# A change to a kernel

A Trainium2 kernel in raw Bass. Each change is traced through the code before it is run; then its result is given, and at the end why.

## The inputs

From the reference program:

~~~python
kernel_name = 'mk_flamingo_gated_d2_seqx_r4_af06a6'
~~~

The reference program's inputs, by name, type and shape:

~~~text
x: float32 [2, 1024, 256]
ctx_2048: float32 [2, 77, 512]
mask_BxS2_if0: int32 [2, 77]
g_xattn: float32 [2]
g_ffn: float32 [2]
L0_xattn_W_in: float32 [256, 256]
L0_xattn_b_in: float32 [256]
L0_xattn_g_res: float32 [256]
L0_xattn_g_init: float32 [512]
L0_ffn_Wr: float32 [256, 8]
L0_ffn_br: float32 [8]
L0_ffn_W1: float32 [8, 256, 1024]
L0_ffn_b1: float32 [8, 1024]
L0_ffn_W2: float32 [8, 1024, 256]
L0_ffn_b2: float32 [8, 256]
L1_xattn_w_qkv: float32 [768, 256]
L1_xattn_w_proj: float32 [256, 256]
L1_xattn_b_proj: float32 [256]
L1_ffn_gate_w: float32 [32, 256]
L1_ffn_w1: float32 [32, 256, 192]
L1_ffn_w3: float32 [32, 256, 192]
L1_ffn_w2: float32 [32, 192, 256]
L1_ffn_e_bias: float32 [32]
~~~

## The kernel

This version passes the check below. Parts that the changes do not touch are left out, as marked.

~~~python
from contextlib import ExitStack, contextmanager
import numpy as np
import concourse.bass as bass
from concourse import mybir
F32 = mybir.dt.float32
BF16 = mybir.dt.bfloat16
U32 = mybir.dt.uint32
I32 = mybir.dt.int32
ALU = mybir.AluOpType
ACT = mybir.ActivationFunctionType
AX = mybir.AxisListType
P = 128
B, S, D = 2, 1024, 256
DK = D // P
NTOK = B * S
NTILE = NTOK // P
TPB = S // P
CL, CD = 77, 512
# ... lines 19 to 21 left out
E1, K1, I1 = 32, 4, 192
# ... lines 23 to 26 left out
HEADS, HD = 16, D // 16
# ... lines 28 to 30 left out
MT = 1 + TPB
# ... lines 32 to 45 left out
EARLY = 26
ATT0 = EARLY * W13_BYTES
class Memory:
    pass
class Chain:
    def __init__(self, eng, sem, carrier=None):
        self.eng, self.sem, self.base, self.k, self.it, self.per, self.carrier = eng, sem, 0, 0, None, 0, carrier
    def __call__(self, ins):
        self.k += 1
        ins.then_inc(self.sem, 1)
        at = self.base + self.k
        self.eng.wait_ge(self.sem, at if self.it is None else self.it * self.per + at)
        if self.carrier is not None:
            self.eng.sem_inc(self.carrier, 1)
    @contextmanager
    def turns(self, it, per, times):
        self.base, self.k, self.it, self.per = self.base + self.k, 0, it, per
        yield
        assert self.k == per, (self.k, per)
        self.base, self.k, self.it = self.base + per * times, 0, None
def tile_loop(eng, n, ring, body):
    for j in range(ring + 1):
        body(j, j % ring, j // ring, j == 0, False)
    turns = (n - 2 - ring) // ring
    with eng.Fori(1, 1 + turns) as t:
        for u in range(ring):
# ... lines 72 to 77 stand in the diff
    v.tensor_tensor(tmp[1], stats[:, :, 1], stats[:, :, 4], ALU.subtract)
    ch(v.tensor_tensor(tmp[2], stats[:, :, 2], stats[:, :, 5], ALU.add))
    v.tensor_scalar(mean, tmp[0], 0.5, None, ALU.mult)
    ch(v.tensor_tensor(tmp[3], tmp[1], tmp[1], ALU.mult))
    ch(v.tensor_scalar(tmp[2], tmp[2], 1.0 / n, None, ALU.mult))
    ch(v.scalar_tensor_tensor(var, tmp[3], 0.25, tmp[2], ALU.mult, ALU.add))
    ch(v.tensor_scalar(ve, var, eps, None, ALU.add))
def make_env(nc, ctx, a, out):
    e = Memory()
    e.nc, e.a, e.out = nc, a, out
    def sb(name, shape, dt=F32):
        return ctx.enter_context(nc.sbuf_tensor(name, shape, dt))
    e.used = []
    def new_semaphore(name):
# ... lines 92 to 98 stand in the diff
    e.ident = sb("ident", [P, P])
    e.identb = sb("identb", [P, P], BF16)
    e.earlier = sb("earlier", [P, P], BF16)
    e.onesb = sb("onesb", [P, P], BF16)
    e.iota = sb("iota", [P, P])
    e.iota_p = sb("iota_p", [P, 1])
    e.steps = sb("steps", [P, NTILE])
    e.stats = sb("stats", [P, NTILE, 6])
    e.mean = sb("mean", [P, NTILE])
    e.rstd = sb("rstd", [P, NTILE])
# ... lines 109 to 112 left out
    e.tg = sb("tanh_gates", [P, 4])
    e.ebias = sb("ebias", [P, E1])
# ... lines 115 to 118 left out
    e.xg = sb("xg", [P, RING1, D])
    e.ysb = sb("ysb", [P, RING1, D])
    e.icol = sb("icol", [P, 4, K1], U32)
    e.ps = ctx.enter_context(nc.psum_tensor("ps", [P, 8, HB], F32))
    def dram(name, shape, dt=F32):
        return nc.dram_tensor(name, shape, dt, kind="Internal").ap()
    e.xn = [dram("xn0", [NTOK, D]), dram("xn1", [NTOK, D])]
# ... lines 126 to 128 left out
    def carve(off, shape, dt=F32, base=e.arena):
        n = int(np.prod(shape))
        words = n * (2 if dt == BF16 else 4) // 4
        v = base[:].rearrange("p a b -> p (a b)") if len(base.shape) == 3 else base[:]
        v = v[:, off // 4: off // 4 + words]
        if dt != F32:
            v = v.bitcast(dt)
        if len(shape) == 2:
            v = v.rearrange("p (a b) -> p a b", b=shape[1])
        if len(shape) == 3:
            v = v.rearrange("p (a b c) -> p a b c", b=shape[1], c=shape[2])
        if len(shape) == 4:
            v = v.rearrange("p (a b c d) -> p a b c d", b=shape[1], c=shape[2], d=shape[3])
        return v
    e.carve = carve
    e.w1 = carve(W1_0, [E0, DK, H0])
    e.w2 = carve(W2_0, [E0, HK0, D])
    e.w13 = carve(0, [E1, DK, 2 * I1])
# ... lines 147 to 150 left out
    e.ctx = carve(o, [B, CD])[0:CL]; o += B * CD * 4
    e.b1T = carve(o, [E0 * HK0]); o += E0 * HK0 * 4
    e.wr = carve(o, [DK, E0]); o += DK * E0 * 4
    e.br = carve(o, [E0]); o += E0 * 4
    e.free0 = o
    e.dep = carve(o, [B, D]); o += B * D * 4
    e.plug = carve(o, [NTOK], BF16); o += NTOK * 2
    e.winT = carve(o, [DK, D]); o += DK * D * 4
# ... lines 159 to 161 left out
    e.bproj = carve(o, [D]); o += D * 4
    e.gateT = carve(o, [DK, E1])
    return e
def prepare(e):
    nc, a, ps = e.nc, e.a, e.ps
    sem = e.sem
# ... lines 168 to 198 left out
    turn = []
# ... lines 200 to 212 left out
    with nc.Block() as block:
# ... lines 214 to 262 left out
        def _(pe):
            pe.wait_ge(consts, 1)
            pe.wait_ge(small_in, 16 * (N_SMALL - 1))
            for n, (src, rows, dst, scale) in enumerate(turn):
                if n >= 4:
                    pe.wait_ge(tr_done, n - 3)
                nc.tensor.transpose(ps[:, n % 4, 0:rows], src, e.ident[0:rows, 0:rows]).then_inc(tr_raw, 1)
            pe.wait_ge(lens_ready, 1)
            nc.tensor.matmul(ps[0:CL, 4, 0:B], tri[0:CL, :], lens[0:CL, :], start=True, stop=True).then_inc(bidx_raw, 1)
# ... lines 272 to 274 left out
            for b in range(B):
                pe.wait_ge(at_ready, b + 1)
                for h in range(S // HB):
                    if b == 0:
                        pe.wait_ge(tr_done, len(turn))
# ... lines 280 to 283 left out
        def _(act):
            act.wait_ge(small_in, 16 * (N_SMALL - 1))
            nc.scalar.activation(e.tg[:], g4, ACT.Tanh)
            for n, (src, rows, dst, scale) in enumerate(turn):
                act.wait_ge(tr_raw, n + 1)
                if scale is None:
                    nc.scalar.activation(dst, ps[:, n % 4, 0:rows], ACT.Copy).then_inc(tr_done, 1)
                else:
                    nc.scalar.activation(dst, ps[:, n % 4, 0:rows], ACT.Copy, scale=scale).then_inc(tr_done, 1)
            act.wait_ge(var_ready, 1)
            nc.scalar.activation(e.std[:], e.ve[:], ACT.Sqrt).then_inc(std_ready, 1)
            act.wait_ge(var_ready, 2)
            nc.scalar.activation(e.std[:], e.ve[:], ACT.Sqrt).then_inc(std_ready, 1)
            act.wait_ge(var_ready, 3)
            nc.scalar.activation(cm[0:CL, 6, :], cm[0:CL, 5, :], ACT.Sqrt).then_inc(std_ready, 1)
        @block.vector
        def _(dve):
# ... lines 301 to 313 left out
            v.tensor_scalar(e.ve[:], e.tmp[:, 1, :], RMS_EPS, None, ALU.add).then_inc(var_ready, 1)
# ... lines 315 to 323 left out
            v.tensor_tensor(c[5], c[0], c[6], ALU.add).then_inc(var_ready, 1)
            dve.wait_ge(std_ready, 3)
            ch(v.reciprocal(c[7], c[6]))
            for b in range(B):
                v.scalar_tensor_tensor(u[0:CL, b, :], e.ctx[:, b, 0:D], cm[0:CL, 7, b:b + 1], ginit[0:CL, :], ALU.mult, ALU.mult).then_inc(u_ready, 1)
            v.tensor_copy(lens[0:CL, :], lens_i[0:CL, :]).then_inc(lens_ready, 1)
            dve.wait_ge(bidx_raw, 1)
            ch(v.tensor_scalar(bidx[0:CL, :], ps[0:CL, 4, 0:B], -1.0, None, ALU.add))
            ch(v.tensor_scalar(wrap[0:CL, :], bidx[0:CL, :], 0.0, float(S), ALU.is_lt, ALU.mult))
            ch(v.tensor_tensor(bidx[0:CL, :], bidx[0:CL, :], wrap[0:CL, :], ALU.add))
            for b in range(B):
                dve.wait_ge(dep_raw, b + 1)
                ch(v.tensor_tensor(e.dep[0:CL, b, :], ps[0:CL, 5 + b, 0:D], bin_[0:CL, :], ALU.add))
            dve.wait_ge(consts, 1)
            for b in range(B):
                row = e.plug[0:CL, b * S:(b + 1) * S]
                v.tensor_scalar(at[0:CL, :], iota_t[0:CL, :], bidx[0:CL, b:b + 1], None, ALU.is_equal).then_inc(at_ready, 1)
# ... lines 341 to 343 left out
                count = ps[0:CL, 2:4, :].rearrange("p a b -> p (a b)")
                ch(v.tensor_tensor_scan(count, at[0:CL, :], at[0:CL, :], 0.0, ALU.add, ALU.max))
                ch(v.tensor_scalar(at[0:CL, :], count, -1.0, 0.0, ALU.add, ALU.max))
                ch(v.tensor_scalar(row, at[0:CL, :], float(CL - 1), None, ALU.min))
def depool_mixer(e):
# ... lines 349 to 399 stand in the diff
    wr = (e.wr, e.gateT)[layer]
    nm = f"rt{layer}_"
    xn_ready, xT_raw, xT_ready = sem(nm + "xn_ready"), sem(nm + "xT_raw"), sem(nm + "xT_ready")
    lg_raw, lg_done, step = sem(nm + "lg_raw"), sem(nm + "lg_done"), sem(nm + "step")
    var_ready, std_ready = sem(nm + "var"), sem(nm + "std")
    U = 4
    stored = [sem(nm + f"xn_stored{u}") for u in range(U)]
    xn = e.carve(0, [U, D], base=e.scr)
    xT = e.carve(U * D * 4, [U, DK, P], base=e.scr)
    e.logits = e.carve(2 * U * D * 4, [NTILE, ne], base=e.scr)
    TURNS = NTILE // U
    with nc.Block() as block:
        @block.vector
        def _(dve):
            v = nc.vector
            ch = Chain(dve, step)
            moments(ch, nc, e.stats, D, e.mean[:], e.var[:], e.ve[:], [e.tmp[:, n, :] for n in range(4)], LN_EPS)
            v.engine_nop().then_inc(var_ready, 1)
# ... lines 418 to 452 stand in the diff
                for u in range(U):
                    i = t * U + u
                    sp.wait_ge(xn_ready, i + 1)
                    sp.dma_start(e.xn[layer][bass.ds(i * P, P), :], xn[:, u, :]).then_inc(stored[u], 16)
            for u in range(U):
# ... lines 458 to 475 stand in the diff
    nm = f"ro{layer}_"
    step, act_in, act_out = sem(nm + "step"), sem(nm + "act_in"), sem(nm + "act_out")
    mask_ready, rank_raw, first_ready, first_raw = sem(nm + "mask"), sem(nm + "rank_raw"), sem(nm + "first"), sem(nm + "first_raw")
    pick_ready, pick_used, token_raw = sem(nm + "pick_ready"), sem(nm + "pick_used"), sem(nm + "token_raw")
    pool_step = sem(nm + "pool_step")
    if layer == 0:
        free = [[e.arena, e.free0, TOP]]
    else:
        done = 2 * 4 * D * 4
        ring = RING1 * D * 4
        free = [[e.scr, 0, done], [e.scr, done + NTILE * E1 * 4, NTILE * D * 4], [e.xg, 0, ring], [e.ysb, 0, ring]]
# ... lines 487 to 493 left out
    N = NTILE * ne
# ... lines 495 to 510 left out
    ex = buf([NTILE, K0]); tot = buf([NTILE])
# ... lines 512 to 514 left out
    with nc.Block() as block:
        if layer == 1:
            @block.sync
            def _(sp):
                for x in range(W2_TOP, E1):
                    load_w2(e, sp, x)
        @block.gpsimd
        def _(pool):
            nc.gpsimd.iota(token, pattern=[[P, NTILE], [0, kk]], base=0, channel_multiplier=1, allow_small_or_imprecise_dtypes=True).then_inc(pool_step, 1)
        @block.scalar
        def _(act):
            act.wait_ge(act_in, 1)
            if layer == 0:
                nc.scalar.activation(ex, ex, ACT.Exp).then_inc(act_out, 1)
            else:
                nc.scalar.activation(sig, e.logits, ACT.Exp, scale=-1.0).then_inc(act_out, 1)
        @block.vector
        def _(dve):
# ... lines 533 to 552 left out
            v.tensor_tensor(maskb, maskb if kk > 2 else chosen[:, 0], chosen[:, kk - 1], ALU.add).then_inc(mask_ready, 1)
            if layer == 0:
                v.tensor_tensor(ex, top[:, :, 0:kk], bc(top[:, :, 0], kk), ALU.subtract).then_inc(act_in, 1)
# ... lines 556 to 605 left out
        def _(pe):
            pe.wait_ge(mask_ready, 1)
            m = maskb.rearrange("p i e -> p (i e)")
            nc.tensor.matmul(ps[:, 0, 0:N], e.earlier[:], m, start=True, stop=True).then_inc(rank_raw, 1)
            nc.tensor.matmul(ps[:, 1, 0:N], e.onesb[:], m, start=True, stop=True).then_inc(rank_raw, 1)
            pe.wait_ge(first_ready, 1)
            nc.tensor.transpose(ps[0:1, 2, 0:P], first, e.ident[:]).then_inc(first_raw, 1)
            def pick(q, u, begin, end):
                pe.wait_ge(pick_ready, q + 1)
                ins = nc.tensor.matmul(ps[:, 3, 0:nt], row_is[:, u, :], col_is[:, u, :], start=begin, stop=end)
                ins.then_inc(token_raw if end else pick_used, 1)
            for u in range(W):
                pick(u, u, u == 0, False)
            with pe.Fori(1, NQ // W - 1) as t:
                for u in range(W):
                    pick(t * W + u, u, False, False)
            for q in range(NQ - W, NQ):
                pick(q, q % W, False, q == NQ - 1)
def gather_tiles(e, layer, block, gathered, x_turned):
# ... lines 625 to 628 left out
    def _(pool):
        icol = e.icol[:].rearrange("p a b -> p (a b)")
        def body(j, r, turn, first, last):
            if not (isinstance(j, int) and j < ring):
                pool.wait_ge(x_turned, j + (1 - ring))
            nc.gpsimd.tensor_copy(icol[:, r:r + 1], e.token_u[:, bass.ds(j, 1)]).then_inc(icol_ready, 1)
            pool.wait_ge(icol_ready, j + 1)
            pool.sem_inc(carrier, 1)
            pool.indirect_dma_start(out=e.xg[:, r, :], out_offset=None, in_=e.xn[layer],
                                    in_offset=bass.IndirectOffsetOnAxis(ap=icol[:, r:r + 1], axis=0)).then_inc(gathered[r], 16)
        for j in range(ring):
            body(j, j, 0, j == 0, False)
        turns = (nt - ring) // ring
        with pool.Fori(1, 1 + turns) as t:
            for u in range(ring):
                body(t * ring + u, u, t, False, False)
        for j in range(ring * (1 + turns), nt):
            body(j, j % ring, j // ring, False, False)
def experts0(e):
    nc, ps, sem = e.nc, e.ps, e.sem
    gathered = [sem(f"e0_gathered{r}") for r in range(RING0)]
    x_turned, xT_ready = sem("e0_x_turned"), sem("e0_xT_ready")
# ... lines 651 to 653 left out
    xT = e.carve(0, [DK, P], base=e.scr)
# ... lines 655 to 659 left out
    with nc.Block() as block:
        gather_tiles(e, 0, block, gathered, x_turned)
        @block.tensor
        def _(pe):
# ... lines 664 to 669 left out
            def down(j):
                ex = pe.value_load(e.expert[0:1, bass.ds(j, 1)], min_val=0, max_val=E0 - 1)
# ... lines 672 to 677 left out
            def body(j, r, turn, first, last):
                ex = pe.value_load(e.expert[0:1, bass.ds(j, 1)], min_val=0, max_val=E0 - 1)
# ... lines 680 to 697 left out
        def _(act):
            def copy_x(j):
                act.wait_ge(x_turned, j + 1)
                nc.scalar.activation(xT.rearrange("p k t -> p (k t)"), ps[:, XB, 0:D], ACT.Copy).then_inc(xT_ready, 1)
            def body(j, r, turn, first, last):
                for n in range(HH):
                    act.wait_ge(h_raw, j * HH + n + 1)
                    nc.scalar.activation(h[:, n * HB:(n + 1) * HB], ps[:, HB0 + n, :], ACT.Copy).then_inc(h_copied, 1)
                if not last:
                    copy_x(j + 1)
            copy_x(0)
            tile_loop(act, NT0, RING0, body)
        @block.vector
        def _(dve):
            v = nc.vector
            def out(j, r, turn, fresh):
                ex = dve.value_load(e.expert[0:1, bass.ds(j, 1)], min_val=0, max_val=E0 - 1)
                if not fresh:
                    dve.wait_ge(y_stored[r], turn * 16)
                dve.wait_ge(y_raw, j + 1)
                v.tensor_tensor(e.ysb[:, r, :], ps[:, YB, 0:D], e.b2bc[:, ex, :], ALU.add).then_inc(y_ready, 1)
            def body(j, r, turn, first, last):
                if not first:
                    out(j - 1, (r - 1) % RING0, turn if r else turn - 1, isinstance(j, int) and j <= RING0)
                ex = dve.value_load(e.expert[0:1, bass.ds(j, 1)], min_val=0, max_val=E0 - 1)
                for k in range(HK0):
                    if k % HALF == 0:
                        dve.wait_ge(h_turned, j * HH + k // HALF + 1)
                    v.tensor_scalar(hT[:, k, :], ps[:, TB + k // HALF, (k % HALF) * P:(k % HALF + 1) * P],
                                    e.b1T[:, bass.ds(ex * HK0 + k, 1)], 0.0, ALU.add, ALU.max).then_inc(hT_ready, 1)
# ... lines 728 to 730 left out
        def _(sp):
            def body(j, r, turn, first, last):
                sp.wait_ge(y_ready, j + 1)
                sp.dma_start(e.y[0][bass.ds(j * P, P), :], e.ysb[:, r, :]).then_inc(y_stored[r], 16)
            tile_loop(sp, NT0, RING0, body)
            for r in range(RING0):
                sp.wait_ge(y_stored[r], 16 * ((NT0 - 1 - r) // RING0 + 1))
def experts1(e):
    nc, ps, sem = e.nc, e.ps, e.sem
    gathered = [sem(f"e1_gathered{r}") for r in range(RING1)]
    x_turned, xT_ready = sem("e1_x_turned"), sem("e1_xT_ready")
    gu_raw, silu_ready, a_ready, a_turned, aT_ready = (sem("e1_" + n) for n in ("gu_raw", "silu_ready", "a_ready", "a_turned", "aT_ready"))
# ... lines 743 to 745 left out
    xT = e.carve(o, [2, DK, P], base=e.scr); o += 2 * DK * P * 4
# ... lines 747 to 754 left out
    with nc.Block() as block:
        gather_tiles(e, 1, block, gathered, x_turned)
        @block.tensor
        def _(pe):
            def turn_x(j, r, turn):
                pe.wait_ge(gathered[r], turn * 16 + 16)
# ... lines 761 to 763 left out
            def gate_up(j, r, ex):
                pe.wait_ge(xT_ready, j + 1)
# ... lines 766 to 773 left out
            def down(j, r):
                ex = expert(j)
                if at_least(j, 2):
                    pe.wait_ge(y_ready, j - 1)
                pe.wait_ge(aT_ready, j + 1)
                for k in range(2):
                    last = nc.tensor.matmul(ps[:, YB + r % 2, 0:D], aT[0:IH, r % 2, k, :], e.w2b[0:IH, ex, k, :], start=(k == 0), stop=(k == 1))
                last.then_inc(y_raw, 1)
            def expert(j):
                return pe.value_load(e.expert[0:1, bass.ds(j, 1)], min_val=0, max_val=E1 - 1)
            def body(j, r, turn, first, last):
# ... lines 785 to 787 left out
                if isinstance(j, int) and j == 2:
                    pe.wait_ge(e.w2_in, 16 * E1)
                if at_least(j, 2):
                    down(j - 2, (r - 2) % RING1)
                if before(j, NT1 - 2):
# ... lines 793 to 799 stand in the diff
                down(j, j % RING1)
        @block.scalar
        def _(act):
            def copy_x(j, r):
                act.wait_ge(x_turned, j + 1)
                nc.scalar.activation(xT[:, r % 2].rearrange("p k t -> p (k t)"), ps[:, XB + r % 2, 0:D], ACT.Copy).then_inc(xT_ready, 1)
            def copy_hidden(j, r):
# ... lines 807 to 809 left out
                nc.scalar.activation(aT[0:IH, r % 2].rearrange("p k t -> p (k t)"), ps[0:IH, TB + r % 2, 0:2 * P], ACT.Copy).then_inc(aT_ready, 1)
            def body(j, r, turn, first, last):
# ... lines 812 to 814 left out
                nc.scalar.activation(silu[:, r % 2], ps[:, GB + r % 2, 0:I1], ACT.Silu).then_inc(silu_ready, 1)
# ... lines 816 to 824 left out
        def _(dve):
            v = nc.vector
            def out(j, r, turn):
                if at_least(j, RING1):
                    dve.wait_ge(y_stored[r], turn * 16)
                dve.wait_ge(y_raw, j + 1)
                v.tensor_copy(e.ysb[:, r, :], ps[:, YB + r % 2, 0:D]).then_inc(y_ready, 1)
            def body(j, r, turn, first, last):
                dve.wait_ge(silu_ready, j + 1)
                if at_least(j, 2):
                    dve.wait_ge(a_turned, j - 1)
                v.tensor_tensor(act_in[:, r % 2], ps[:, GB + r % 2, I1:2 * I1], silu[:, r % 2], ALU.mult).then_inc(a_ready, 1)
                if at_least(j, 2):
                    out(j - 2, (r - 2) % RING1, turn if r >= 2 else turn - 1)
            tile_loop(dve, NT1, RING1, body)
            for j in (NT1 - 2, NT1 - 1):
                out(j, j % RING1, j // RING1)
        @block.sync
        def _(sp):
            def body(j, r, turn, first, last):
                sp.wait_ge(y_ready, j + 1)
                sp.dma_start(e.y[1][bass.ds(j * P, P), :], e.ysb[:, r, :]).then_inc(y_stored[r], 16)
            tile_loop(sp, NT1, RING1, body)
            for r in range(RING1):
                sp.wait_ge(y_stored[r], 16 * ((NT1 - 1 - r) // RING1 + 1))
def combine(e, layer):
    nc, sem = e.nc, e.sem
    kk = (K0, K1)[layer]
    nm = f"co{layer}_"
    U = 4
    got = [sem(nm + f"got{u}") for u in range(U)]
    icol_ready, carrier, added, step = sem(nm + "icol_ready"), sem(nm + "carrier"), sem(nm + "added"), sem(nm + "step")
    stored = sem(nm + "stored")
    yg = e.carve(0, [U, kk, D], base=e.scr)
    TURNS = NTILE // U
    last_layer = layer == 1
    with nc.Block() as block:
        @block.gpsimd
        def _(pool):
            def body(t, u, wait):
                i = t * U + u
                if wait:
                    pool.wait_ge(added, i - (U - 1))
                nc.gpsimd.tensor_copy(e.icol[:, u, 0:kk], e.slot_u[:, i, 0:kk]).then_inc(icol_ready, 1)
                pool.wait_ge(icol_ready, i + 1)
                pool.sem_inc(carrier, 1)
                for k in range(kk):
                    pool.indirect_dma_start(out=yg[:, u, k, :], out_offset=None, in_=e.y[layer],
                                            in_offset=bass.IndirectOffsetOnAxis(ap=e.icol[:, u, k:k + 1], axis=0)).then_inc(got[u], 16)
            for u in range(U):
                body(0, u, False)
            with pool.Fori(1, TURNS) as t:
                for u in range(U):
                    body(t, u, True)
        @block.vector
        def _(dve):
            v = nc.vector
            ch = Chain(dve, step)
            with dve.Fori(0, TURNS) as t:
                with ch.turns(t, U * kk, TURNS):
                    for u in range(U):
                        i = t * U + u
                        dve.wait_ge(got[u], t * (16 * kk) + 16 * kk)
                        ch(v.tensor_scalar(yg[:, u, 0, :], yg[:, u, 0, :], e.gate[:, i, 0:1], None, ALU.mult))
                        for k in range(1, kk):
                            ch(v.scalar_tensor_tensor(yg[:, u, 0, :], yg[:, u, k, :], e.gate[:, i, k:k + 1], yg[:, u, 0, :], ALU.mult, ALU.add))
                        v.scalar_tensor_tensor(e.x[:, i, :], yg[:, u, 0, :], e.tg[:, 2 + layer:3 + layer], e.x[:, i, :], ALU.mult, ALU.add).then_inc(added, 1)
                        if not last_layer:
                            dve.wait_ge(added, i + 1)
                            v.bn_stats(e.stats[:, i, :], e.x[:, i, :])
        @block.sync
        def _(sp):
            if last_layer:
                o = e.out.rearrange("b (t p) d -> p (b t) d", p=P)
                with sp.Fori(0, NTILE) as i:
                    sp.wait_ge(added, i + 1)
                    sp.dma_start(o[:, i, :], e.x[:, i, :]).then_inc(stored, 16)
                sp.wait_ge(stored, 16 * NTILE)
def attention_buffers(e):
# ... lines 904 to 919 left out
    e.neg = e.neg_all[:, 0:3 * GH * TPB // 2].rearrange("p (n h t) -> p n h t", n=3, h=GH)
    e.rec = buf([TPB // 2, GH])
    e.sums = buf([TPB // 2, GH, HD + 1])
    e.att = e.carve(0, [NTILE, D], base=e.scr)
def project_qkv(e):
    nc, ps, sem, a = e.nc, e.ps, e.sem, e.a
    step, var_ready, std_ready = sem("qkv_step"), sem("qkv_var"), sem("qkv_std")
    xn_ready, xT_raw, xT_ready, v_raw, v_done = (sem("qkv_" + n) for n in ("xn_ready", "xT_raw", "xT_ready", "v_raw", "v_done"))
    unit_raw, part0, left1, part1, unit_done = (sem("qkv_" + n) for n in ("unit_raw", "part0", "left1", "part1", "unit_done"))
    c_raw, stored = sem("qkv_c_raw"), [sem(f"qkv_stored{n}") for n in range(4)]
    U = 4
# ... lines 931 to 934 left out
    UB = 4
    with nc.Block() as block:
        def chunks(eng, body):
            with eng.Fori(0, B) as b, eng.Fori(0, CH // B) as h:
# ... lines 939 to 946 stand in the diff
            def body(b, h, c):
                for n in range(4):
                    sp.wait_ge(unit_done, c * 4 + (5 + n))
                    if n < 2:
                        dst = qp[n, :, :, bass.ds(c * HB, HB)]
                    else:
                        dst = kp[n - 2, :, b, :, bass.ds(h * HB + CL, HB)]
                    sp.dma_start(dst, e.parts[:, n, :, :]).then_inc(stored[n], 16)
# ... lines 955 to 960 stand in the diff
                nc.tensor.transpose(ps[:, UB + n, 0:CL], e.ctx[:, n // DK, (n % DK) * P:(n % DK + 1) * P], e.ident[0:CL, 0:CL]).then_inc(unit_raw, 1)
            def body(b, h, c):
                for u in range(U):
                    pe.wait_ge(xn_ready, c * U + u + 1)
                    for k in range(DK):
                        last = nc.tensor.transpose(ps[:, u % 2, k * P:(k + 1) * P], e.xn_a[:, u, k * P:(k + 1) * P], e.ident[:])
                    last.then_inc(xT_raw, 1)
                    pe.wait_ge(xT_ready, c * U + u + 1)
# ... lines 969 to 979 left out
        def _(act):
            act.wait_ge(var_ready, 1)
            nc.scalar.activation(e.std[:], e.ve[:], ACT.Sqrt).then_inc(std_ready, 1)
            def first_part(n, w, scale):
                nc.scalar.activation(e.parts[:, n, 0, 0:w], ps[:, UB + n, 0:w], ACT.Copy, scale=scale).then_inc(part0, 1)
            def second_part(n, w):
                nc.scalar.activation(e.parts[:, n, 1, 0:w], e.left[:, n, 0:w], ACT.Copy).then_inc(part1, 1)
# ... lines 987 to 992 left out
            def body(b, h, c):
                for u in range(U):
                    act.wait_ge(xT_raw, c * U + u + 1)
                    nc.scalar.activation(e.xT_a[:, :, u * P:(u + 1) * P], ps[:, u % 2, 0:D].rearrange("p (k t) -> p k t", k=DK), ACT.Copy).then_inc(xT_ready, 1)
                for n in range(4):
                    act.wait_ge(unit_raw, c * 4 + (5 + n))
                    act.wait_ge(stored[n], c * 16 + 16)
# ... lines 1000 to 1005 left out
        def _(dve):
# ... lines 1007 to 1014 left out
            dve.sem_inc(v_done, 2)
            def split(n, at, w, scale):
                dve.wait_ge(part0, at)
                v.scalar_tensor_tensor(e.left[:, n, 0:w], ps[:, UB + n, 0:w], scale, e.parts[:, n, 0, 0:w], ALU.mult, ALU.subtract).then_inc(left1, 1)
            def third(n, at, w):
                dve.wait_ge(part1, at)
                v.tensor_tensor(e.parts[:, n, 2, 0:w], e.left[:, n, 0:w], e.parts[:, n, 1, 0:w], ALU.subtract).then_inc(unit_done, 1)
# ... lines 1022 to 1025 left out
            def body(b, h, c):
                for u in range(U):
                    i = c * U + u
                    v.tensor_scalar(e.xn_a[:, u, :], e.x[:, i, :], e.mean[:, bass.ds(i, 1)], e.rstd[:, bass.ds(i, 1)], ALU.subtract, ALU.mult).then_inc(xn_ready, 1)
                for u in range(U):
                    dve.wait_ge(v_raw, c * U + u + 1)
                    v.tensor_copy(e.v_all[:, b, h * U + (1 + u), :], ps[:, 2 + u % 2, 0:D]).then_inc(v_done, 1)
                for n in range(4):
                    split(n, c * 4 + (5 + n), HB, SCALE[n // 2])
                for n in range(4):
                    third(n, c * 4 + (5 + n), HB)
# ... lines 1037 to 1045 stand in the diff
LATE, NEXT, AHEAD = 0, 1, 2
HALF_AT, PREV_AT = MT + 1, 1
INVERT = 3
SPREAD = (2, 3, 4, 4, 3, 4, 3, 4, 4, 3, 3, 4, 4, 3, 4, 4, 4, 4)
SPLIT_AT = {LATE: 5, NEXT: 14}
# ... lines 1051 to 1053 left out
def attend(e):
    nc, ps, sem = e.nc, e.ps, e.sem
    loaded = [sem(f"at_loaded{u}") for u in range(2)]
# ... lines 1057 to 1061 left out
    step, carrier = sem("at_step"), sem("at_carrier")
# ... lines 1063 to 1115 left out
    with nc.Block() as block:
        @block.sync
        def _(sp):
            qv = e.qp.rearrange("c (g h r) t -> c g r h t", h=GH, r=HD)
            kv = e.kp.rearrange("c (g h r) b t -> c g r h b t", h=GH, r=HD)
            def load(g, u):
                b, gg = batch_of(g)
                for n, (cq, ck) in enumerate(zip(QB, KB)):
                    rows = slice(n * HD, (n + 1) * HD)
                    sp.dma_start(e.q_aug[u][rows, 0, :, :], qv[cq, gg, :, :, bass.ds(b * S, HB)]).then_inc(loaded[u], 16)
                    sp.dma_start(e.k_aug[u][rows, :, 0:KEYS], kv[ck, gg, :, :, b, :]).then_inc(loaded[u], 16)
                for n, cq in enumerate(QB):
                    sp.dma_start(e.q_aug[u][n * HD:(n + 1) * HD, 1, :, :], qv[cq, gg, :, :, bass.ds(b * S + HB, HB)]).then_inc(q2_loaded[u], 16)
# ... lines 1129 to 1201 left out
        def _(pe):
# ... lines 1203 to 1232 left out
            def weigh(g, u, s):
                mt = s % MT
                k0, rows = key_rows(mt)
# ... lines 1236 to 1242 left out
            def score(g, u, s, h):
                c, mt = divmod(s, MT)
                k0, rows = key_rows(mt)
# ... lines 1246 to 1307 left out
        def _(act):
# ... lines 1309 to 1318 left out
            def body(g, u, first, last):
                odds.at(misc_before(g))
                for s in range(STEPS):
                    rows = key_rows(s % MT)[1]
                    for h in range(GH):
# ... lines 1324 to 1326 left out
                        nc.scalar.activation(e.prob[s % 2][0:rows, h, :], ps[0:rows, SB + (s * GH + h) % NSB, :], ACT.Exp).then_inc(p_ready, 1)
# ... lines 1328 to 1343 left out
        def _(dve):
# ... lines 1345 to 1361 left out
            def invert(count, use):
# ... lines 1363 to 1365 left out
                v.reciprocal(e.rec, e.sums[:, :, :, HD]).then_inc(half_inverted, 1)
# ... lines 1367 to 1372 left out
            def body(g, u, first, last):
                odds.at(misc_before(g))
                before = maxima_before(g)
                for s in range(STEPS):
# ... lines 1377 to 1391 left out
                    for what, which, n in order:
# ... lines 1393 to 1395 left out
                        if what == "ctx":
# ... lines 1397 to 1409 left out
            groups(dve, body)
            invert(NGRP * 2, odds.next())
def next_of(g, u):
    return (g + 1 - (1 - u)) // 2
def project_out(e):
# ... lines 1415 to 1428 stand in the diff
        def _(pool):
# ... lines 1430 to 1472 stand in the diff
        attention_buffers(e)
        for stage, *args in ((prepare,), (depool_mixer,), (router, 0), (route, 0), (experts0,), (combine, 0)):
            stage(e, *args)
        nc.clear_and_free_semaphores(e.used)
        nc.all_engine_barrier()
# ... lines 1478 to 1480 left out
NAMES = ("x", "ctx_2048", "mask_BxS2_if0", "g_xattn", "g_ffn", "L0_xattn_W_in", "L0_xattn_b_in", "L0_xattn_g_res", "L0_xattn_g_init",
         "L0_ffn_Wr", "L0_ffn_br", "L0_ffn_W1", "L0_ffn_b1", "L0_ffn_W2", "L0_ffn_b2", "L1_xattn_w_qkv", "L1_xattn_w_proj",
         "L1_xattn_b_proj", "L1_ffn_gate_w", "L1_ffn_w1", "L1_ffn_w3", "L1_ffn_w2", "L1_ffn_e_bias")
def kernel(**inputs):
# ... lines 1485 to 1489 left out
    out = nc.dram_tensor("out", (B, S, D), F32, kind="ExternalOutput").ap()
    flamingo_block(nc, out, **aps)
    return run_bass_kernel_spmd(nc, [arrays], core_ids=[0]).results[0]["out"]
~~~

## The check

Each version is built for the chip and then run in the instruction-level simulator with its race detector on. The run must end, and the outputs must be finite and agree with the reference within bounds. A version can fail by a data race, a semaphore race, a deadlock, NaN or inf, wrong values, a read of memory that it has not written, or a refusal by the build. The simulator fills memory that was never written with NaN and refuses most reads of bytes that still belong to an earlier tile. The race detector takes semaphore waits and drains, with what follows from them, as order. Queue order serves between TensorE's matmuls and transposes, except in the row-tile case below; on another engine it does not order a compute instruction's write after an earlier compute instruction's read, whatever the distance. It also counts as data races, when nothing orders them, two engines on one PSUM bank and 32-partition quadrant, reads included; two matmuls from different row tiles of one tiling mode into one bank and quadrant; and two Pool instructions in which different Q7 cores both read or both write the same 16 partitions, the cores being counted from each operand's start partition. A wait on an engine's compute instruction covers its earlier compute instructions. Most reads of SBUF or PSUM bytes last written under another tensor's name are refused, padding included.

## Change 1, to the kernel above

~~~diff
--- before.py
+++ after.py
@@ -72,6 +72,12 @@
             body(t * ring + (1 + u), (1 + u) % ring, t + (1 + u) // ring, False, False)
     for j in range(1 + ring + turns * ring, n):
         body(j, j % ring, j // ring, False, j == n - 1)
+def skewed(eng, turns, ahead, behind):
+    ahead(0)
+    with eng.Fori(0, turns - 1) as t:
+        ahead(t + 1)
+        behind(t)
+    behind(turns - 1)
 def moments(ch, nc, stats, n, mean, var, ve, tmp, eps):
     v = nc.vector
     v.tensor_tensor(tmp[0], stats[:, :, 1], stats[:, :, 4], ALU.add)
@@ -92,7 +98,7 @@
         e.used.append(nc.alloc_semaphore(name=name))
         return e.used[-1]
     e.sem = new_semaphore
-    e.w0_in, e.w13_in, e.w2_in = (ctx.enter_context(nc.semaphore(n)) for n in ("w0_in", "w13_in", "w2_in"))
+    e.w0_in, e.w13_early, e.w13_in, e.w2_in = (ctx.enter_context(nc.semaphore(n)) for n in ("w0_in", "w13_early", "w13_in", "w2_in"))
     e.x = sb("x_resident", [P, NTILE, D])
     e.arena = sb("arena", [P, ARENA // 4])
     e.scr = sb("scratch", [P, NTILE * D])
@@ -349,51 +355,74 @@
     nc, ps, sem = e.nc, e.ps, e.sem
     xn_ready, xT_raw, xT_ready = sem("mix_xn_ready"), sem("mix_xT_raw"), sem("mix_xT_ready")
     mixed_raw, x_new = sem("mix_raw"), sem("mix_x_new")
+    oh_ready = sem("mix_oh_ready")
     U = 4
+    TURNS = NTILE // U
     xn = e.carve(0, [U, D], base=e.scr)
-    oh = e.carve(U * D * 4, [U, P], base=e.scr)
-    xT = e.carve(U * (D + P) * 4, [U, DK, P], base=e.scr)
+    xT = e.carve(U * D * 4, [U, DK, P], base=e.scr)
+    oh = e.carve(2 * U * D * 4, [U, P], base=e.scr)
     with nc.Block() as block:
-        def loop(eng, body):
-            with eng.Fori(0, B) as b, eng.Fori(0, TPB // U) as h:
-                for u in range(U):
-                    body[0](b, h, u, b * TPB + h * U + u, b * (TPB // U) + h)
-                if len(body) > 1:
-                    for u in range(U):
-                        body[1](b, h, u, b * TPB + h * U + u, b * (TPB // U) + h)
         @block.vector
         def _(dve):
             v = nc.vector
+            dve.sem_inc(xT_raw, U)
             dve.sem_inc(x_new, U)
-            def norm(b, h, u, i, t):
-                v.tensor_scalar(xn[:, u, :], e.x[:, i, :], e.mean[:, bass.ds(i, 1)], e.rstd[:, bass.ds(i, 1)], ALU.subtract, ALU.mult)
-                v.tensor_scalar(oh[0:CL, u, :], e.plug[0:CL, bass.ds(i * P, P)], e.iota_p[0:CL, :], None, ALU.is_equal).then_inc(xn_ready, 1)
-            def mix(b, h, u, i, t):
-                dve.wait_ge(mixed_raw, i + 1)
-                v.scalar_tensor_tensor(e.x[:, i, :], ps[:, 4 + u, 0:D], e.tg[:, 0:1], e.x[:, i, :], ALU.mult, ALU.add).then_inc(x_new, 1)
-                dve.wait_ge(x_new, i + (U + 1))
-                v.bn_stats(e.stats[:, i, :], e.x[:, i, :])
-            loop(dve, (norm, mix))
+            def norm(t):
+                for u in range(U):
+                    i = t * U + u
+                    dve.wait_ge(xT_raw, i + 1)
+                    v.tensor_scalar(xn[:, u, :], e.x[:, i, :], e.mean[:, bass.ds(i, 1)], e.rstd[:, bass.ds(i, 1)], ALU.subtract, ALU.mult).then_inc(xn_ready, 1)
+            def patches(t):
+                for u in range(U):
+                    v.tensor_scalar(oh[0:CL, u, :], e.plug[0:CL, bass.ds((t * U + u) * P, P)], e.iota_p[0:CL, :], None, ALU.is_equal).then_inc(oh_ready, 1)
+            def mix(t):
+                for u in range(U):
+                    i = t * U + u
+                    dve.wait_ge(mixed_raw, i + 1)
+                    v.scalar_tensor_tensor(e.x[:, i, :], ps[:, 4 + u, 0:D], e.tg[:, 0:1], e.x[:, i, :], ALU.mult, ALU.add).then_inc(x_new, 1)
+                for u in range(U):
+                    i = t * U + u
+                    dve.wait_ge(x_new, i + (U + 1))
+                    v.bn_stats(e.stats[:, i, :], e.x[:, i, :])
+            norm(0)
+            with dve.Fori(0, TURNS - 1) as t:
+                patches(t)
+                norm(t + 1)
+                mix(t)
+            patches(TURNS - 1)
+            mix(TURNS - 1)
         @block.tensor
         def _(pe):
-            def turn(b, h, u, i, t):
-                pe.wait_ge(xn_ready, i + 1)
-                for k in range(DK):
-                    last = nc.tensor.transpose(ps[:, u, k * P:(k + 1) * P], xn[:, u, k * P:(k + 1) * P], e.ident[:])
-                last.then_inc(xT_raw, 1)
-            def mix(b, h, u, i, t):
-                pe.wait_ge(xT_ready, i + 1)
-                pe.wait_ge(x_new, i + 1)
-                for k in range(DK):
-                    nc.tensor.matmul(ps[:, 4 + u, 0:D], xT[:, u, k, :], e.winT[:, k, :], start=(k == 0), stop=False)
-                nc.tensor.matmul(ps[:, 4 + u, 0:D], oh[0:CL, u, :], e.dep[0:CL, b, :], start=False, stop=True).then_inc(mixed_raw, 1)
-            loop(pe, (turn, mix))
+            def turn(t):
+                for u in range(U):
+                    pe.wait_ge(xn_ready, t * U + u + 1)
+                    if not isinstance(t, int):
+                        pe.wait_ge(xT_ready, t * U + u - (U - 1))
+                    for k in range(DK):
+                        last = nc.tensor.transpose(ps[:, u, k * P:(k + 1) * P], xn[:, u, k * P:(k + 1) * P], e.ident[:])
+                    last.then_inc(xT_raw, 1)
+            def mix(t):
+                for u in range(U):
+                    i = t * U + u
+                    pe.wait_ge(xT_ready, i + 1)
+                    pe.wait_ge(oh_ready, i + 1)
+                    pe.wait_ge(x_new, i + 1)
+                    for k in range(DK):
+                        nc.tensor.matmul(ps[:, 4 + u, 0:D], xT[:, u, k, :], e.winT[:, k, :], start=(k == 0), stop=False)
+                    nc.tensor.matmul(ps[:, 4 + u, 0:D], oh[0:CL, u, :], e.dep[0:CL, t // (TPB // U), :], start=False, stop=True).then_inc(mixed_raw, 1)
+            skewed(pe, TURNS, turn, mix)
         @block.scalar
         def _(act):
-            def copy(b, h, u, i, t):
-                act.wait_ge(xT_raw, i + 1)
-                nc.scalar.activation(xT[:, u, :, :].rearrange("p k t -> p (k t)"), ps[:, u, 0:D], ACT.Copy).then_inc(xT_ready, 1)
-            loop(act, (copy,))
+            def copy(t):
+                for u in range(U):
+                    i = t * U + u
+                    act.wait_ge(xT_raw, i + (U + 1))
+                    if not isinstance(t, int):
+                        act.wait_ge(mixed_raw, i - (U - 1))
+                    nc.scalar.activation(xT[:, u, :, :].rearrange("p k t -> p (k t)"), ps[:, u, 0:D], ACT.Copy).then_inc(xT_ready, 1)
+            copy(0)
+            with act.Fori(1, TURNS) as t:
+                copy(t)
 def router(e, layer):
     nc, ps, sem = e.nc, e.ps, e.sem
     ne = (E0, E1)[layer]
@@ -418,35 +447,36 @@
             dve.wait_ge(std_ready, 1)
             ch(v.reciprocal(e.rstd[:], e.std[:]))
             dve.sem_inc(lg_done, U)
-            def norm(t, u, wait):
-                if wait:
-                    dve.wait_ge(stored[u], t * 16)
-                i = t * U + u
-                v.tensor_scalar(xn[:, u, :], e.x[:, i, :], e.mean[:, bass.ds(i, 1)], e.rstd[:, bass.ds(i, 1)], ALU.subtract, ALU.mult).then_inc(xn_ready, 1)
-            def logit(t, u):
-                i = t * U + u
-                dve.wait_ge(lg_raw, i + 1)
-                if layer == 0:
-                    v.tensor_tensor(e.logits[:, i, :], ps[:, 4 + u, 0:ne], e.br, ALU.add).then_inc(lg_done, 1)
-                else:
-                    v.tensor_copy(e.logits[:, i, :], ps[:, 4 + u, 0:ne]).then_inc(lg_done, 1)
-            for u in range(U):
-                norm(0, u, False)
-            for u in range(U):
-                logit(0, u)
-            with dve.Fori(1, TURNS) as t:
-                for u in range(U):
-                    norm(t, u, True)
-                for u in range(U):
-                    logit(t, u)
+            def norm(t):
+                for u in range(U):
+                    i = t * U + u
+                    if not isinstance(t, int):
+                        dve.wait_ge(stored[u], t * 16)
+                        dve.wait_ge(xT_raw, i - (U - 1))
+                    v.tensor_scalar(xn[:, u, :], e.x[:, i, :], e.mean[:, bass.ds(i, 1)], e.rstd[:, bass.ds(i, 1)], ALU.subtract, ALU.mult).then_inc(xn_ready, 1)
+            def logit(t):
+                for u in range(U):
+                    i = t * U + u
+                    dve.wait_ge(lg_raw, i + 1)
+                    if layer == 0:
+                        v.tensor_tensor(e.logits[:, i, :], ps[:, 4 + u, 0:ne], e.br, ALU.add).then_inc(lg_done, 1)
+                    else:
+                        v.tensor_copy(e.logits[:, i, :], ps[:, 4 + u, 0:ne]).then_inc(lg_done, 1)
+            skewed(dve, TURNS, norm, logit)
         @block.scalar
         def _(act):
             act.wait_ge(var_ready, 1)
             nc.scalar.activation(e.std[:], e.ve[:], ACT.Sqrt).then_inc(std_ready, 1)
-            with act.Fori(0, TURNS) as t:
-                for u in range(U):
-                    act.wait_ge(xT_raw, t * U + u + 1)
+            def copy(t):
+                for u in range(U):
+                    i = t * U + u
+                    act.wait_ge(xT_raw, i + 1)
+                    if not isinstance(t, int):
+                        act.wait_ge(lg_raw, i - (U - 1))
                     nc.scalar.activation(xT[:, u, :, :].rearrange("p k t -> p (k t)"), ps[:, u, 0:D], ACT.Copy).then_inc(xT_ready, 1)
+            copy(0)
+            with act.Fori(1, TURNS) as t:
+                copy(t)
         @block.sync
         def _(sp):
             with sp.Fori(0, TURNS) as t:
@@ -458,18 +488,22 @@
                 sp.wait_ge(stored[u], 16 * TURNS)
         @block.tensor
         def _(pe):
-            with pe.Fori(0, TURNS) as t:
+            def turn(t):
                 for u in range(U):
                     pe.wait_ge(xn_ready, t * U + u + 1)
+                    if not isinstance(t, int):
+                        pe.wait_ge(xT_ready, t * U + u - (U - 1))
                     for k in range(DK):
                         last = nc.tensor.transpose(ps[:, u, k * P:(k + 1) * P], xn[:, u, k * P:(k + 1) * P], e.ident[:])
                     last.then_inc(xT_raw, 1)
+            def logit(t):
                 for u in range(U):
                     pe.wait_ge(xT_ready, t * U + u + 1)
                     pe.wait_ge(lg_done, t * U + u + 1)
                     for k in range(DK):
                         last = nc.tensor.matmul(ps[:, 4 + u, 0:ne], xT[:, u, k, :], wr[:, k, :], start=(k == 0), stop=(k == DK - 1))
                     last.then_inc(lg_raw, 1)
+            skewed(pe, TURNS, turn, logit)
 def route(e, layer):
     nc, ps, sem = e.nc, e.ps, e.sem
     ne, kk, nt = ((E0, K0, NT0), (E1, K1, NT1))[layer]
@@ -793,7 +827,8 @@
                     turn_x(j + 2, (r + 2) % RING1, turn + (r + 2) // RING1)
             for j in range(2):
                 turn_x(j, j, 0)
-            pe.wait_ge(e.w13_in, 32 * E1)
+            pe.wait_ge(e.w13_early, 32 * EARLY)
+            pe.wait_ge(e.w13_in, 32 * (E1 - EARLY))
             tile_loop(pe, NT1, RING1, body)
             turn_hidden(NT1 - 1, (NT1 - 1) % RING1)
             for j in (NT1 - 2, NT1 - 1):
@@ -939,8 +974,6 @@
                 body(b, h, b * (CH // B) + h)
         @block.sync
         def _(sp):
-            for ex in range(EARLY):
-                load_w13(e, sp, ex)
             for n in range(4):
                 sp.wait_ge(unit_done, n + 1)
                 sp.dma_start(kp[n % DK, :, n // DK, :, 0:CL], e.parts[:, n, :, 0:CL]).then_inc(stored[n], 16)
@@ -955,6 +988,10 @@
             chunks(sp, body)
             for n in range(4):
                 sp.wait_ge(stored[n], 16 * (CH + 1))
+        @block.gpsimd
+        def _(pool):
+            for ex in range(EARLY):
+                load_w13(e, pool, ex, e.w13_early)
         @block.tensor
         def _(pe):
             for n in range(4):
@@ -1037,9 +1074,9 @@
             chunks(dve, body)
 def load_w2(e, eng, ex):
     eng.dma_start(e.w2b[0:IH, ex, :, :], e.a["L1_ffn_w2"][ex].rearrange("(k p) d -> p k d", p=IH)).then_inc(e.w2_in, 16)
-def load_w13(e, eng, ex):
-    eng.dma_start(e.w13[:, ex, :, 0:I1], e.a["L1_ffn_w1"][ex].rearrange("(k p) i -> p k i", p=P)).then_inc(e.w13_in, 16)
-    eng.dma_start(e.w13[:, ex, :, I1:2 * I1], e.a["L1_ffn_w3"][ex].rearrange("(k p) i -> p k i", p=P)).then_inc(e.w13_in, 16)
+def load_w13(e, eng, ex, loaded):
+    eng.dma_start(e.w13[:, ex, :, 0:I1], e.a["L1_ffn_w1"][ex].rearrange("(k p) i -> p k i", p=P)).then_inc(loaded, 16)
+    eng.dma_start(e.w13[:, ex, :, I1:2 * I1], e.a["L1_ffn_w3"][ex].rearrange("(k p) i -> p k i", p=P)).then_inc(loaded, 16)
 STEPS = 2 * MT
 HT = TPB // 2
 MAXES = 2 * GH * HT
@@ -1415,14 +1452,15 @@
     nc, ps, sem, a = e.nc, e.ps, e.sem, e.a
     in_ready, aT_raw, aT_ready, o_raw, biased, x_new = (sem("pj_" + n) for n in ("in_ready", "aT_raw", "aT_ready", "o_raw", "biased", "x_new"))
     U = 4
-    rows = sums = e.xg[:]
+    rows = e.xg[:]
+    sums = e.att
     aT = e.ysb[:].rearrange("p u (k t) -> p u k t", k=DK)
     TURNS = NTILE // U
     with nc.Block() as block:
         @block.sync
         def _(sp):
             for ex in range(EARLY, E1):
-                load_w13(e, sp, ex)
+                load_w13(e, sp, ex, e.w13_in)
             for ex in range(W2_TOP):
                 load_w2(e, sp, ex)
         @block.gpsimd
@@ -1430,43 +1468,58 @@
             with pool.Fori(0, TURNS) as t:
                 for u in range(U):
                     i = t * U + u
-                    pool.wait_ge(x_new, i + 1)
+                    pool.wait_ge(aT_raw, i + 1)
                     pool.sem_inc(biased, 1)
                     nc.gpsimd.tensor_copy(rows[:, u, :], e.att[:, i, :]).then_inc(in_ready, 1)
         @block.tensor
         def _(pe):
-            with pe.Fori(0, TURNS) as t:
+            def turn(t):
                 for u in range(U):
                     pe.wait_ge(in_ready, t * U + u + 1)
+                    if not isinstance(t, int):
+                        pe.wait_ge(aT_ready, t * U + u - (U - 1))
                     for k in range(DK):
                         last = nc.tensor.transpose(ps[:, u, k * P:(k + 1) * P], rows[:, u, k * P:(k + 1) * P], e.ident[:])
                     last.then_inc(aT_raw, 1)
+            def project(t):
                 for u in range(U):
                     pe.wait_ge(aT_ready, t * U + u + 1)
+                    pe.wait_ge(x_new, t * U + u + 1)
                     for k in range(DK):
                         last = nc.tensor.matmul(ps[:, 4 + u, 0:D], aT[:, u, k, :], e.wprojT[:, k, :], start=(k == 0), stop=(k == DK - 1))
                     last.then_inc(o_raw, 1)
+            skewed(pe, TURNS, turn, project)
         @block.scalar
         def _(act):
-            with act.Fori(0, TURNS) as t:
-                for u in range(U):
-                    act.wait_ge(aT_raw, t * U + u + 1)
+            def copy(t):
+                for u in range(U):
+                    i = t * U + u
+                    act.wait_ge(aT_raw, i + (U + 1))
+                    if not isinstance(t, int):
+                        act.wait_ge(o_raw, i - (U - 1))
                     nc.scalar.activation(aT[:, u, :, :].rearrange("p k t -> p (k t)"), ps[:, u, 0:D], ACT.Copy).then_inc(aT_ready, 1)
+            copy(0)
+            with act.Fori(1, TURNS) as t:
+                copy(t)
         @block.vector
         def _(dve):
             v = nc.vector
             step = sem("pj_step")
-            ch = Chain(dve, step)
             dve.sem_inc(x_new, U)
+            dve.sem_inc(aT_raw, U)
             with dve.Fori(0, TURNS) as t:
-                with ch.turns(t, U, TURNS):
-                    for u in range(U):
-                        i = t * U + u
-                        dve.wait_ge(o_raw, i + 1)
-                        ch(v.tensor_tensor(sums[:, u, :], ps[:, 4 + u, 0:D], e.bproj, ALU.add))
-                        v.scalar_tensor_tensor(e.x[:, i, :], sums[:, u, :], e.tg[:, 1:2], e.x[:, i, :], ALU.mult, ALU.add).then_inc(x_new, 1)
-                        dve.wait_ge(x_new, i + (U + 1))
-                        v.bn_stats(e.stats[:, i, :], e.x[:, i, :])
+                for u in range(U):
+                    i = t * U + u
+                    dve.wait_ge(o_raw, i + 1)
+                    v.tensor_tensor(sums[:, i, :], ps[:, 4 + u, 0:D], e.bproj, ALU.add).then_inc(step, 1)
+                for u in range(U):
+                    i = t * U + u
+                    dve.wait_ge(step, i + 1)
+                    v.scalar_tensor_tensor(e.x[:, i, :], sums[:, i, :], e.tg[:, 1:2], e.x[:, i, :], ALU.mult, ALU.add).then_inc(x_new, 1)
+                for u in range(U):
+                    i = t * U + u
+                    dve.wait_ge(x_new, i + (U + 1))
+                    v.bn_stats(e.stats[:, i, :], e.x[:, i, :])
 def flamingo_block(nc, out, **inputs):
     with ExitStack() as ctx:
         e = make_env(nc, ctx, inputs, out)
~~~

### Trace

1. Hunks in order.
 - `skewed` is a new helper: ahead(0), then ahead(t+1) and behind(t), then behind(last).
 - `make_env` adds the semaphore `w13_early`.
 - `depool_mixer` moves `xT` and `oh` in `e.scr`, adds `oh_ready`, primes `xT_raw` by U from DVE, and skews DVE, PE and ACT (banks 0-3 and 4-7).
 - `router` skews DVE, ACT and PE over `xn`, `xT` and banks 0-7.
 - `experts1` waits on two weight semaphores.
 - `project_qkv` moves 26 experts' w13 loads from SP to Pool.
 - `load_w13` takes a semaphore.
 - `project_out` puts `sums` in `e.att`, has Pool wait on `aT_raw`, skews PE and ACT, and splits DVE into three passes.

2. Mixer layout. NTILE = 16, U = 4, TURNS = 4. `xn` takes bytes 0-4095 and `xT` 4096-8191. `oh` starts at `2 * U * D * 4` = 8192 and holds 4·128·4 = 2048 bytes, ending at 10240. Scratch is 16384 bytes per partition, so nothing overlaps or overruns.

3. Mixer `xn`. `norm` waits `xT_raw >= i+1`.
 - Tiles 0-3 are met by the priming 4. Tile 4 needs 5, which is PE's transpose of tile 0, the last reader of slot 0. Tile 15 needs 16 = 4+12, the transpose of tile 11.
 - Both DVE and PE increment `xT_raw`. Can one wait be met in different ways? PE's first increment needs `xn_ready >= 1`, from a norm that follows DVE's own wait on the primed value. All PE increments come after the priming, so each value has one meaning.
 - ACT's `i + (U + 1)` is 5 for tile 0, which is exactly that transpose.

4. Mixer PSUM and `xT`.
 - `turn(t)` rewrites bank u after `xT_ready >= i-3`. For tile 4 that is 1, ACT's copy of tile 0.
 - ACT rewrites `xT[u]` after `mixed_raw >= i-3`. For tile 4 that is 1, so the last matmul of tile 0 and its earlier ones are complete.
 - PE enters bank 4+u after `x_new >= i+1`. For tile 4 that is 5 = 4+1, DVE's read of tile 0. No engine pair shares a bank unordered.

5. Mixer `oh`. `patches(1)` has no wait of its own. On the DVE queue it stands behind `mix(0)`, which waits `mixed_raw` 1 to 4. Those matmuls were the readers of `oh` slots 0-3. `patches(3)`, after the loop, stands behind `mix(2)` and its wait for 12. PE waits `oh_ready >= i+1`, so the new separate increment is consumed.

6. Mixer `e.x`. DVE reads tile i in `norm` and later writes it in `mix`. Queue order does not serve there. The chain `xn_ready`, `xT_raw`, `xT_ready`, `mixed_raw`, then DVE's `wait_ge(mixed_raw, i + 1)` orders the write. `bn_stats` waits for `i+5`: for tile 0, 5 = 4+1. For tile 15 it is 20, the total.

7. Mixer liveness. PE runs turn0, turn1, mix0, turn2, mix1, turn3, mix2, mix3. DVE runs norm0, patches0, norm1, mix0, patches1, norm2, mix1, patches2, norm3, mix2, patches3, mix3.
 - turn1 needs norm1 (which needs turn0) and copy0.
 - mix0 needs patches0 and copy0.
 - norm2 needs turn1. turn2 needs copy1, which needs turn1 and mix0. Both are earlier on PE.
 - The last turn repeats this, and the counts end at 16, or at 20 for the primed `xT_raw` and `x_new`. No cycle.

8. Index `t // (TPB // U)` is t // 2: 0, 0, 1 in the loop and 3//2 = 1 after. Each batch is two turns, so it is right and inside `e.dep`. Does the builder take `//` on a loop value? `next_of` divides an expression by 2, but its callers are left out. A dynamic index into a PE operand is printed in `e.w2b[0:IH, ex, k, :]`. A small risk stays.

9. Router.
 - `ahead(t + 1)` is not an int, so norm(1) waits `stored[u] >= 16` and `xT_raw >= 1..4`. Both readers of `xn[u]`, the store DMA and PE, are therefore complete. norm(3) waits 48 and 9..12, right for turn 2.
 - In `stored[u]`, can two DMAs in flight mix? The store for turn t needs norm(t), which waited for the previous one's full 16, so no.
 - PE's turn waits `xT_ready >= i-3` before bank u. ACT waits `lg_raw >= i-3` before `xT[u]`. PE waits `lg_done >= i+1` with 4 primed, so tile 4 waits for DVE's read of tile 0.

10. Router liveness. turn1 needs norm1 and copy0. logit0 on PE needs copy0 and the primed `lg_done`. norm2 follows DVE's logit0, which needs PE's logit0, ahead of turn2 on PE. copy1 needs turn1 and `lg_raw` 1..4. It closes, also for norm3 and logit3.

11. w13 loads. Pool issues 52 DMAs, 32 per expert on `w13_early`: 26·32 = 832, the waited value `32 * EARLY`. SP's six add 192 on `w13_in`, matching `32 * (E1 - EARLY)`. Both waits are full totals, so partial completions cannot pass.
 - The destination range is the one SP filled from this same block, with no wait inside it.
 - Is software descriptor generation a space problem? Each DMA has 256 row runs, about 17 descriptors per engine. 52 of them give 884 of 16 bytes = 14144 bytes, under the 16 KiB carveout that the Trainium skill's page on debugging hangs names. There is no cast.
 - The semaphore is context-owned and outside `e.used`, so the clear between layers does not touch it.

12. `project_out`, Pool and `aT_raw`. Pool waits `aT_raw >= i+1`: tiles 0-3 on the primed 4, tile 4 on 5 (PE's transpose of tile 0 from `rows[0]`), tile 15 on 16. PE's first increment needs `in_ready`, hence Pool's wait, hence DVE's priming. The two sources are ordered again. ACT's tile 0 waits 5.

13. `project_out`, `sums = e.att`. DVE overwrites att tile i, which Pool reads. Is the copy complete? DVE waits `o_raw >= i+1`; that matmul waited `aT_ready >= i+1`; ACT waited `aT_raw >= i+5`; the transpose waited `in_ready >= i+1`, Pool's completion. Ordered. Other tiles are disjoint, and a 16-tile `e.att` fills the 16384-byte scratch exactly. Engine and memory are legal: one PSUM input, with SBUF output.

14. `project_out`, the rest.
 - `step >= i+1` orders each sum before its read, and the total is 16. `x_new >= i+5` orders `bn_stats`.
 - PE enters bank 4+u after `x_new >= i+1`. For tile 4 that is 5, the update of tile 0, which followed `step >= 1`, the PSUM read's completion.
 - ACT writes `aT[u]` after `o_raw >= i-3`; PE rewrites bank u after `aT_ready >= i-3`.
 - turn1 needs copy0 and Pool's tiles 4-7, which need turn0. project1 needs DVE's turn 0, which needs project0. turn2 needs copy1, which needs turn1 and project0. Nothing circular remains, through turn3, project2 and project3.

15. Weighing. No fault was found. The riskiest new access is DVE's write of `sums[:, i, :]` over bytes Pool copies, closed by `dve.wait_ge(o_raw, i + 1)` through PE, ACT and `in_ready`. Next is `aT_raw` and `xT_raw` with increments from two engines, closed by the priming preceding every PE increment. What remains is builder behaviour on `//` and registers. The forecast is a pass.

Verdict before the run: it passes the check (chance of passing: 86 in 100).

### Result

The version passed the check.

## Why change 1 passed

A near version failed with a data race:

~~~text
PsumBankConflict: PSUM bank conflict (core 0): PE WRITE(ps) and the earlier Activation READ(ps) both use PSUM bank 0, partitions 0-31, and nothing orders them: the earlier instruction is Activation instruction #28 and engine PE is only synchronized with Activation instructions through #27.
Prior Instruction I-774 : ACT Activation wait:S[mix_xT_raw]>=R[Activation_tmp_771] out=[dt.float32@scratch_set+1024:[[4096, 128], [1, 256]]] in=[dt.float32@ps_set:[[4096, 128], [1, 256]], 0, 1, 0] func=ActivationFunctionType.Copy  update:S[mix_xT_ready]++1
[cut]
~~~

From that version to this one (the hunks that bear on the fault; 7 others are left out):

~~~diff
--- before.py
+++ after.py
@@ -397,4 +397,6 @@
                 for u in range(U):
                     pe.wait_ge(xn_ready, t * U + u + 1)
+                    if not isinstance(t, int):
+                        pe.wait_ge(xT_ready, t * U + u - (U - 1))
                     for k in range(DK):
                         last = nc.tensor.transpose(ps[:, u, k * P:(k + 1) * P], xn[:, u, k * P:(k + 1) * P], e.ident[:])
@@ -412,9 +414,14 @@
         @block.scalar
         def _(act):
-            with act.Fori(0, TURNS) as t:
+            def copy(t):
                 for u in range(U):
                     i = t * U + u
                     act.wait_ge(xT_raw, i + (U + 1))
+                    if not isinstance(t, int):
+                        act.wait_ge(mixed_raw, i - (U - 1))
                     nc.scalar.activation(xT[:, u, :, :].rearrange("p k t -> p (k t)"), ps[:, u, 0:D], ACT.Copy).then_inc(xT_ready, 1)
+            copy(0)
+            with act.Fori(1, TURNS) as t:
+                copy(t)
 def router(e, layer):
     nc, ps, sem = e.nc, e.ps, e.sem
@@ -461,8 +468,14 @@
             act.wait_ge(var_ready, 1)
             nc.scalar.activation(e.std[:], e.ve[:], ACT.Sqrt).then_inc(std_ready, 1)
-            with act.Fori(0, TURNS) as t:
-                for u in range(U):
-                    act.wait_ge(xT_raw, t * U + u + 1)
+            def copy(t):
+                for u in range(U):
+                    i = t * U + u
+                    act.wait_ge(xT_raw, i + 1)
+                    if not isinstance(t, int):
+                        act.wait_ge(lg_raw, i - (U - 1))
                     nc.scalar.activation(xT[:, u, :, :].rearrange("p k t -> p (k t)"), ps[:, u, 0:D], ACT.Copy).then_inc(xT_ready, 1)
+            copy(0)
+            with act.Fori(1, TURNS) as t:
+                copy(t)
         @block.sync
         def _(sp):
@@ -479,4 +492,6 @@
                 for u in range(U):
                     pe.wait_ge(xn_ready, t * U + u + 1)
+                    if not isinstance(t, int):
+                        pe.wait_ge(xT_ready, t * U + u - (U - 1))
                     for k in range(DK):
                         last = nc.tensor.transpose(ps[:, u, k * P:(k + 1) * P], xn[:, u, k * P:(k + 1) * P], e.ident[:])
@@ -1461,4 +1477,6 @@
                 for u in range(U):
                     pe.wait_ge(in_ready, t * U + u + 1)
+                    if not isinstance(t, int):
+                        pe.wait_ge(aT_ready, t * U + u - (U - 1))
                     for k in range(DK):
                         last = nc.tensor.transpose(ps[:, u, k * P:(k + 1) * P], rows[:, u, k * P:(k + 1) * P], e.ident[:])
@@ -1474,8 +1492,14 @@
         @block.scalar
         def _(act):
-            with act.Fori(0, TURNS) as t:
-                for u in range(U):
-                    act.wait_ge(aT_raw, t * U + u + (U + 1))
+            def copy(t):
+                for u in range(U):
+                    i = t * U + u
+                    act.wait_ge(aT_raw, i + (U + 1))
+                    if not isinstance(t, int):
+                        act.wait_ge(o_raw, i - (U - 1))
                     nc.scalar.activation(aT[:, u, :, :].rearrange("p k t -> p (k t)"), ps[:, u, 0:D], ACT.Copy).then_inc(aT_ready, 1)
+            copy(0)
+            with act.Fori(1, TURNS) as t:
+                copy(t)
         @block.vector
         def _(dve):
~~~

The likeliest break is the order that `skewed` gives PE in the mixer: `turn(1)` is issued before `mix(0)`. In the kernel before the change, each trip's `mix` waited for all four ACT copies before the next trip transposed into banks 0-3. The skew removes that cover.

`pe.wait_ge(xT_ready, t * U + u - (U - 1))` replaces it. Tile 4 waits for 1, ACT's copy of tile 0 out of bank 0; tile 15 waits for 12, the copy of tile 11.

The near version differs here by lacking that line. Its message names a PE write and ACT's read of `ps`, both on bank 0, partitions 0-31, with PE synchronized only through Activation #27 while I-774 is #28. I-774 is the mixer copy on `mix_xT_raw`. The PE side is cut, but is likely tile 4's transpose. The rule, that two engines on one bank and quadrant need an order, comes from the message and the Trainium skill's page on PSUM.

The skew also removes the order that kept ACT off `xT[u]` until the matmuls had read it. `act.wait_ge(mixed_raw, i - (U - 1))` restores it. The near version lacks that line too, and the matching waits in `router` and `project_out`; those faults were not run.

The trace in hindsight. The forecast was right. Step 4 decided it: it names both the wait before bank u and the wait before `xT[u]`, with tile 4 needing 1 in each case. Steps 9 and 14 do the same for the router and the projection.



Step 8 left open whether `//` on a loop value builds; the printed code could not settle that, since the callers of `next_of` are left out, but the pass does. Step 11's 52·17 = 884 descriptors and 14144 bytes recount, but placing them against 16 KiB rests on a guess about how the rings use the carveout. The simulator pass shows the build accepts the loads and settles nothing about that space on a chip.

To carry over. When a loop is skewed so that the next turn's transposes are issued before this turn's matmuls, recount each reused PSUM bank and SBUF slot for its own reader wait, because the waits inside the matmul stage no longer precede the overwrite.
